# A change to a kernel

A Trainium2 kernel in raw Bass. Each change is traced through the code before it is run; then its result is given, and at the end why.

## The inputs

The reference program's inputs, by name, type and shape:

~~~text
x: float32 [6250, 512]
src: int32 [106250]
dst: int32 [106250]
edge_weight: float32 [106250]
L0_gnn_W_gcn: float32 [512, 128]
L0_gnn_b_gcn: float32 [128]
L0_gnn_W_fc: float32 [512, 128]
L0_gnn_b_fc: float32 [512]
L1_gnn_virt_h: float32 [1, 512]
L1_gnn_virt_edge_index: int32 [2, 1]
L1_gnn_Wq: float32 [512, 512]
L1_gnn_Wk: float32 [512, 512]
L1_gnn_Wv: float32 [512, 512]
L1_gnn_bn_gamma: float32 [512]
L1_gnn_bn_beta: float32 [512]
~~~

## The kernel

This version passes the check below. Parts that the changes do not touch are left out, as marked.

~~~python
import concourse.bass as bass
from concourse import mybir
from contextlib import ExitStack
# ... lines 4 to 33 stand in the diff
            engine.wait_ge(sem, (self.n + (1 - back)) * per)
    def wait_ring(self, engine, sems, per, back=0):
        if not self.fixed or self.turn - back >= 0:
            engine.wait_ge(sems[self.r], (self.turn + (1 - back)) * per)
def build_program(nc, x, src, dst, edge_weight, W_gcn, b_gcn, W_fc, b_fc, Wq, Wk, Wv, gamma, beta, out):
    N, D = x.shape
    E = src.shape[0]
    HID = W_gcn.shape[1]
    HEADS = 8
    DH = D // HEADS
    KT = D // P
    NB = -(-N // P)
    TAIL = N - (NB - 1) * P
# ... lines 47 to 52 stand in the diff
    NONE = NB * P
    assert (NONE + 1) * CHUNK < 1 << 24 and NG * P * CHUNK < 1 << 24
    assert HID == P and NS <= 512 and D == 512
    ctx = ExitStack()
    with ctx:
        def sb(name, shape, dt=f32):
            return ctx.enter_context(nc.sbuf_tensor(name, shape, dt))
        def sem(name):
            return ctx.enter_context(nc.semaphore(name))
# ... lines 62 to 64 left out
        kv_dram = dram("kv_rows", (NB * P, 2 * D))
        x1_dram = dram("x1_rows", (NB * P, D))
        h1_dram = dram("h1_rows", (NB * P, D))
        dst_padded = nc.dram_tensor("dst_padded", (NG * P, CHUNK), i32, kind="Internal").ap()
        ordered = [nc.dram_tensor(f"ordered_{n}", (NG * P * CHUNK, 1), i32, kind="Internal").ap()
                   for n in ("dst", "src", "weight")]
        att = sb("att", [P, (NB + 1) * AW])
        rows_of = sb("rows_of", [P, NS, 2], i32)
        dst_in_block = sb("dst_in_block", [P, NS, 2])
        weight_of = sb("weight_of", [P, NS, 2])
        row_number = sb("row_number", [P, 1])
# ... lines 76 to 93 stand in the diff
                self.at = at
            def take(self, *shape):
                n = 1
                for s in shape:
                    n *= s
                assert self.at + n <= ARENA, "arena"
                v = arena[:, self.at:self.at + n]
                self.at += n
                if len(shape) == 2:
                    v = v.rearrange("p (a b) -> p a b", a=shape[0])
# ... lines 104 to 128 stand in the diff
        onehotT = c.take(2, 2, P)
        message_at = c.take(RING, 2, AW)
        message = message_at.rearrange("p r t (h w) -> p r t h w", h=HEADS)
        product = c.take(2, 2, D)
        score = c.take(2, 2, HEADS)
        c = Carver()
# ... lines 135 to 137 left out
        recip_z = c.take(NB, HEADS)
# ... lines 139 to 143 left out
            def take(self, *shape, dt=f32):
                n = 1
                for s in shape:
                    n *= s
                v = att[:, self.at:self.at + n]
                self.at += n
                if dt != f32:
                    v = v.bitcast(dt)
                if len(shape) == 2:
                    v = v.rearrange("p (a b) -> p a b", a=shape[0])
                return v
# ... lines 155 to 162 left out
        block_f = c.take(NS)
# ... lines 164 to 169 left out
        later = c.take(NG, NS)
# ... lines 171 to 188 left out
        bank = ctx.enter_context(nc.psum_tensor("bank", [P, 8, 512], f32))
# ... lines 190 to 202 left out
        weights_in = sem("weights_in")
# ... lines 204 to 211 left out
        tables_ready = sem("tables_ready")
        fcT_in_psum = sem("fcT_in_psum")
        fcT_ready = sem("fcT_ready")
        w_qkv_in = sem("w_qkv_in")
        act_go = sem("act_go")
        pool_go = sem("pool_go")
        sp_go = sem("sp_go")
        vec_go = sem("vec_go")
        class NodeSems:
            def __init__(self, tag):
                self.x_in = [sem(f"{tag}_x_in{r}") for r in range(RING)]
                self.stats_done = sem(f"{tag}_stats_done")
                self.aggr_done = sem(f"{tag}_aggr_done")
                self.var_ready = sem(f"{tag}_var_ready")
                self.std_ready = sem(f"{tag}_std_ready")
                self.scale_ready = sem(f"{tag}_scale_ready")
                self.norm_ready = sem(f"{tag}_norm_ready")
                self.h_ready = sem(f"{tag}_h_ready")
                self.turned = sem(f"{tag}_turned")
                self.hT_ready = sem(f"{tag}_hT_ready")
# ... lines 232 to 248 stand in the diff
        index2_ready = sem("index2_ready")
        kv_gathered = [sem(f"kv_gathered{r}") for r in range(RING)]
        onehot_ready = sem("onehot_ready")
# ... lines 252 to 297 left out
        def node_rows(t, n):
            if isinstance(n, int):
                return t[n * P:min(N, (n + 1) * P), :] if t is x or t is out else t[n * P:(n + 1) * P, :]
            return t[bass.ds(n * P, P), :]
        def used(t, n, tile):
            if isinstance(n, int) and (t is x or t is out):
                return tile[0:min(P, N - n * P)]
            return tile
        def message_of(it, t):
            to = message[:, it.r, t, :, :]
            return (to[:, :, 0:DH], kv_in[:, it.r, t, D:2 * D].rearrange("p (h d) -> p h d", h=HEADS),
                    to[:, :, DH:DH + 1].broadcast_to([P, HEADS, DH]))
        def slot_column(table, it, t=None):
            flat = table[:, :, :].rearrange("p j t -> p (j t)")
            at, n = (it.n * 2, 2) if t is None else (it.n * 2 + t, 1)
# ... lines 313 to 318 stand in the diff
        @block.sync
        def _(sp):
            sp.wait_ge(padded, 4)
            loads.append(load_chunks(sp, dst_raw, dst, E) + load_chunks(sp, next_raw, dst[1:E], E - 1)
                         + load_chunks(sp, src_raw, src, E) + load_chunks(sp, w_rows, edge_weight, E))
            sp.dma_start(w_gcn[:, :, :], W_gcn.rearrange("(k p) n -> p k n", p=P)).then_inc(weights_in, 16)
# ... lines 325 to 330 stand in the diff
                    it.wait(sp, n0.h_ready, back=RING)
                    sp.sem_inc(sp_go, 1)
                    sp.dma_start(used(x, it.n, xt[:, it.r, :]), node_rows(x, it.n)).then_inc(n0.x_in[it.r], 16)
                it = Item(turn, place, -4, NB)
                if it.exists:
                    it.wait(sp, n0.evacuated)
# ... lines 337 to 372 stand in the diff
                it = Item(turn, place, 2, NB)
                if it.exists:
                    it.wait(sp, with_h, back=RING)
                    sp.sem_inc(sp_go, 1)
                    sp.dma_start(h1_in[:, it.r, :], node_rows(h1_dram, it.n)).then_inc(h1_back[it.r], 16)
            run_steps(sp, NB, 2, 0, step_h)
            def step_y(turn, place):
                it = Item(turn, place, 2, NB)
                if it.exists:
                    it.wait_ring(sp, y_stored, 16, back=1)
                    sp.sem_inc(sp_go, 1)
                    sp.dma_start(x1_in[:, it.r, :], node_rows(x1_dram, it.n)).then_inc(x1_back[it.r], 16)
                it = Item(turn, place, -1, NB)
                if it.exists:
                    it.wait(sp, y_ready)
                    sp.sem_inc(sp_go, 1)
                    sp.dma_start(node_rows(out, it.n), used(out, it.n, x1_in[:, it.r, :])).then_inc(y_stored[it.r], 16)
# ... lines 390 to 393 left out
        def _(pool):
# ... lines 395 to 409 left out
            with pool.If(unsorted > 0):
                pool.dma_start(dst_padded.rearrange("(g p) k -> p g k", p=P), dst_raw).then_inc(dst_stored, 16)
                pool.wait_ge(dst_stored, 16)
                with pool.Fori(0, NG * P) as row:
                    pool.wait_ge(row_read, row + 1)
                    pool.sem_inc(pool_go, 1)
                    pool.dma_start(row_raw, dst_padded[bass.ds(row, 1), :].broadcast_to([P, CHUNK])).then_inc(row_in, 16)
                pool.wait_ge(ranked, 1)
                with pool.Fori(0, NG * CHUNK) as col:
# ... lines 419 to 422 left out
                    pool.sem_inc(pool_go, 1)
                    for to, frm, out_sem in zip(ordered, staged[1:], column_out):
                        pool.indirect_dma_start(out=to, out_offset=bass.IndirectOffsetOnAxis(ap=staged[0], axis=0),
                                                in_=frm, in_offset=None).then_inc(out_sem, 16)
                    for out_sem in column_out:
                        pool.wait_ge(out_sem, col * 16 + 16)
                        pool.sem_inc(pool_go, 1)
                for to, frm in zip((dst_raw, src_raw, w_rows.bitcast(i32)), ordered):
                    pool.dma_start(to, frm.rearrange("(g p k) a -> p g (k a)", g=NG, p=P)).then_inc(reordered, 16)
                pool.wait_ge(reordered, 48)
            pool.sem_inc(edges_final, 1)
# ... lines 434 to 459 stand in the diff
                    in_offset=bass.IndirectOffsetOnAxis(ap=gather_rows[:, it.r, t:t + 1], axis=0),
                ).then_inc(kv_gathered[it.r], 16)
            def step2(turn, place):
                ahead = Item(turn, place, 3, NS)
                if ahead.exists:
                    ahead.wait(pool, index2_ready)
                    ahead.wait(pool, message1_ready, back=RING)
                    ahead.wait(pool, message0_ready, back=RING)
                    pool.sem_inc(pool_go, 1)
                    gather_kv(ahead, 0)
                it = Item(turn, place, 0, NS)
                if it.exists:
                    it.wait(pool, score_ready)
                    pool.sem_inc(pool_go, 1)
# ... lines 474 to 478 left out
                if it.exists:
                    it.wait(pool, weight_ready)
                    it.wait(pool, att_summed, back=RING)
                    nc.gpsimd.tensor_tensor(*message_of(it, 0), ALU.mult).then_inc(message0_ready, 1)
            run_steps(pool, NS, 3, 0, step2)
            pool.wait_ge(norm_in, 32)
            def bias2(turn, place):
                it = Item(turn, place, 1, NB)
                if it.exists:
                    it.wait_ring(pool, x1_back, 16)
                    nc.gpsimd.tensor_tensor(x1_in[:, it.r, :], x1_in[:, it.r, :], beta_b, ALU.add).then_inc(x1_biased, 1)
            run_steps(pool, NB, 1, 0, bias2)
        def node_act(act, s, turn, place):
            it = Item(turn, place, 0, NB)
            if it.exists:
                it.wait(act, s.var_ready)
                nc.scalar.activation(scale[:, it.r:it.r + 1], spread[:, it.r:it.r + 1], ACT.Sqrt).then_inc(s.std_ready, 1)
            it = Item(turn, place, -1, NB)
# ... lines 497 to 549 stand in the diff
                    it.wait_ring(act, kv_gathered, 32, back=1)
                    act.sem_inc(act_go, 1)
                    nc.scalar.activation(gather_rows[:, it.r, :], slot_column(rows_of, it),
                                         ACT.Copy).then_inc(index2_ready, 1)
                it = Item(turn, place, 1, NS)
                if it.exists:
                    it.wait(act, onehot_turned)
                    it.wait(act, queries_ready, back=2)
                    nc.scalar.activation(onehotT[:, it.r % 2, :, :], bank[:, 6 + it.r % 2, 0:CHUNK].rearrange(
                        "p (t e) -> p t e", t=2), ACT.Copy).then_inc(onehotT_ready, 1)
                it = Item(turn, place, 0, NS)
                if it.exists:
                    it.wait(act, clipped)
                    it.wait(act, att_summed, back=RING)
                    nc.scalar.activation(message[:, it.r, :, :, DH], score[:, it.r % 2, :, :], ACT.Exp,
                                         scale=DH ** -0.5).then_inc(weight_ready, 1)
                    it.wait(act, weight_ready)
                    for h in range(HEADS):
                        last = nc.scalar.activation(message[:, it.r, 1, h, 0:DH],
                                                    kv_in[:, it.r, 1, D + h * DH:D + (h + 1) * DH], ACT.Copy,
                                                    scale=message[:, it.r, 1, h, DH:DH + 1])
                    last.then_inc(message1_ready, 1)
            run_steps(act, NS, 4, 0, step2)
            def squares(turn, place):
# ... lines 574 to 576 left out
                act.sem_inc(act_go, 1)
                at = it.n * AW
# ... lines 579 to 582 left out
            nc.scalar.activation(scale_b, scale_b, ACT.Sqrt).then_inc(bn_std_ready, 1)
        def rank_edges(dve):
# ... lines 585 to 588 left out
            dve.sem_inc(row_read, 1)
            with dve.Fori(0, NG * P) as row:
# ... lines 591 to 593 left out
                dve.sem_inc(row_read, 1)
# ... lines 595 to 619 left out
            dve.sem_inc(ranked, 1)
        @block.vector
        def _(dve):
            steps = [0]
            def link(instruction):
                steps[0] += 1
# ... lines 626 to 633 stand in the diff
            nc.vector.tensor_tensor(falls, next_raw, dst_raw, ALU.is_lt).then_inc(order_counted, 1)
            dve.wait_ge(order_counted, 1)
            nc.vector.tensor_reduce(fall_count, falls.rearrange("p g k -> p (g k)"), AX.X, ALU.add).then_inc(order_counted, 1)
            dve.wait_ge(order_summed, 1)
            link(nc.vector.tensor_scalar(out_of_order[:, :], bank[0:1, 0, 0:1], 1.0, None, ALU.min))
            dve.sem_inc(order_known, 1)
            unsorted = dve.value_load(out_of_order[0:1, 0:1], min_val=0, max_val=1)
            with dve.If(unsorted > 0):
# ... lines 642 to 650 left out
            for g in range(NG):
                last = nc.vector.tensor_scalar(later[:, g, :], slot_no, chunk_end[:, g:g + 1], None, ALU.is_gt)
            last.then_inc(later_ready, 1)
            dve.wait_ge(chunk_counted, 1)
            link(nc.vector.tensor_copy(chunk_of, bank[:, 0, 0:NS]))
# ... lines 656 to 658 left out
            link(nc.vector.tensor_tensor(block_f, slot_no, chunk_of, ALU.subtract))
            nc.vector.tensor_scalar(block_base, block_f, float(P), None, ALU.mult)
# ... lines 661 to 666 stand in the diff
                nc.vector.tensor_copy(rows_of[:, :, t], bank[:, 3 + t, 0:NS])
                last = nc.vector.tensor_copy(weight_of[:, :, t], bank[:, 5 + t, 0:NS])
            last.then_inc(tables_ready, 1)
            dve.wait_ge(tables_ready, 1)
            dve.wait_ge(fcT_in_psum, 1)
            nc.vector.tensor_copy(w_fcT, bank[:, 7, :]).then_inc(fcT_ready, 1)
# ... lines 673 to 682 stand in the diff
                    dve.sem_inc(vec_go, 1)
                    nc.vector.bn_aggr(mean_var[:, it.r, :], stats[:, it.r, :]).then_inc(s.aggr_done, 1)
                    it.wait(dve, s.aggr_done)
                    nc.vector.tensor_scalar(spread[:, it.r:it.r + 1], mean_var[:, it.r, 1:2], LN_EPS, None,
                                            ALU.add).then_inc(s.var_ready, 1)
                it = Item(turn, place, -1, NB)
                if it.exists:
                    it.wait(dve, s.std_ready)
                    nc.vector.reciprocal(scale[:, it.r:it.r + 1], scale[:, it.r:it.r + 1]).then_inc(s.scale_ready, 1)
                    it.wait(dve, s.scale_ready)
                    nc.vector.scalar_tensor_tensor(shift[:, it.r:it.r + 1], mean_var[:, it.r, 0:1], -1.0,
                                                   scale[:, it.r:it.r + 1], ALU.mult, ALU.mult).then_inc(s.norm_ready, 1)
            def step0(turn, place):
                node_stats(n0, turn, place)
                it = Item(turn, place, -3, NB)
                if it.exists:
                    it.wait(dve, n0.projected)
                    it.wait_ring(dve, n0.stored, 16, back=1)
                    nc.vector.tensor_copy(xg_out[:, it.r, :], bank[:, 2 + it.r % 2, 0:HID]).then_inc(n0.evacuated, 1)
            run_steps(dve, NB, 0, 3, step0)
            sums = att[:, :].rearrange("p (b w) -> p b w", w=AW)
            nc.vector.memset(sums[:, :, D:AW], 0.0)
# ... lines 705 to 746 stand in the diff
                if it.exists:
                    it.wait(dve, weight_ready, back=2)
# ... lines 749 to 751 left out
                    nc.vector.tensor_tensor(product[:, it.r % 2, :, :], kv_in[:, it.r, :, 0:D], bank[:, 2 * (it.r % 2):2 * (it.r % 2) + 2, :],
                                            ALU.mult).then_inc(product_ready, 1)
                    it.wait(dve, product_ready)
                    nc.vector.tensor_reduce(score[:, it.r % 2, :, :].rearrange("p t h -> p (t h)"),
                                            product[:, it.r % 2, :, :].rearrange("p t (h d) -> p (t h) d", h=HEADS),
                                            AX.X, ALU.add).then_inc(score_ready, 1)
# ... lines 758 to 760 left out
                if it.exists:
# ... lines 762 to 765 left out
                    to = att[:, bass.ds(b * AW, AW)].rearrange("p (a w) -> p a w", a=2)
                    nc.vector.scalar_tensor_tensor(to, to, slot_scalar(same_block, it), bank[:, 4:6, 0:HALF],
                                                   ALU.mult, ALU.add).then_inc(att_added, 1)
# ... lines 769 to 783 left out
            def attend(turn, place):
# ... lines 785 to 789 left out
                nc.vector.tensor_tensor(part.rearrange("p (h d) -> p h d", h=HEADS), v, rz.unsqueeze(2).broadcast_to([P, HEADS, DH]), ALU.mult).then_inc(attended, 1)
                it.wait_ring(dve, h1_back, 16)
                it.wait(dve, attended)
                nc.vector.tensor_tensor(row(it), part, h1_in[:, it.r, :], ALU.add).then_inc(with_h, 1)
# ... lines 794 to 801 left out
            nc.vector.tensor_scalar(scale_b, bank[:, 1, :], 1.0 / N, BN_EPS, ALU.mult, ALU.add).then_inc(bn_var_ready, 1)
# ... lines 803 to 806 left out
            def finish(turn, place):
                it = Item(turn, place, 0, NB)
                nc.vector.tensor_tensor(row(it), row(it), scale_b, ALU.mult).then_inc(scaled, 1)
                it.wait(dve, scaled)
                it.wait(dve, x1_biased)
                nc.vector.tensor_tensor(x1_in[:, it.r, :], row(it), x1_in[:, it.r, :], ALU.add).then_inc(y_ready, 1)
            run_steps(dve, NB, 0, 0, finish)
        @block.tensor
        def _(pe):
            def turn_rows(s, it, to):
                for k in range(KT):
                    last = nc.tensor.transpose(to[:, k * P:(k + 1) * P], ht[:, it.r, k * P:(k + 1) * P], ident[:, :])
                last.then_inc(s.turned, 1)
            pe.wait_ge(order_counted, 2)
            nc.tensor.matmul(bank[:, 0, 0:1], ones[:, :], fall_count, start=True, stop=True).then_inc(order_summed, 1)
# ... lines 822 to 832 left out
            pe.wait_ge(weights_in, 64)
            for k in range(KT):
                last = nc.tensor.transpose(bank[:, 7, k * P:(k + 1) * P], w_fc_rows[:, k, :], ident[:, :])
            last.then_inc(fcT_in_psum, 1)
            pe.wait_ge(tables_ready, 1)
            def step0(turn, place):
                it = Item(turn, place, -1, NB)
                if it.exists:
                    it.wait(pe, n0.h_ready)
                    it.wait(pe, n0.hT_ready, back=2)
                    turn_rows(n0, it, bank[:, it.r % 2, :])
                it = Item(turn, place, -2, NB)
                if it.exists:
                    it.wait(pe, n0.hT_ready)
                    it.wait(pe, n0.evacuated, back=2)
                    for k in range(KT):
                        last = nc.tensor.matmul(bank[:, 2 + it.r % 2, 0:HID], hT[:, it.r % 2, k * P:(k + 1) * P],
# ... lines 850 to 893 stand in the diff
                    it.wait(pe, onehot_ready)
                    it.wait(pe, onehotT_ready, back=2)
                    for t in range(2):
                        last = nc.tensor.transpose(bank[:, 6 + it.r % 2, t * P:(t + 1) * P], onehot[:, it.r, t, :],
                                                   ident[:, :])
# ... lines 899 to 931 left out
            def sum_squares(turn, place):
# ... lines 933 to 937 left out
                last.then_inc(var_summed if it.fixed and it.n == NB - 1 else square_read, 1)
# ... lines 939 to 957 left out
~~~

## The check

Each version is built for the chip and then run in the instruction-level simulator with its race detector on. The run must end, and the outputs must be finite and agree with the reference within bounds. A version can fail by a data race, a semaphore race, a deadlock, NaN or inf, wrong values, a read of memory that it has not written, or a refusal by the build. The simulator fills memory that was never written with NaN and refuses most reads of bytes that still belong to an earlier tile. The race detector takes semaphore waits and drains, with what follows from them, as order. Queue order serves between TensorE's matmuls and transposes, except in the row-tile case below; on another engine it does not order a compute instruction's write after an earlier compute instruction's read, whatever the distance. It also counts as data races, when nothing orders them, two engines on one PSUM bank and 32-partition quadrant, reads included; two matmuls from different row tiles of one tiling mode into one bank and quadrant; and two Pool instructions in which different Q7 cores both read or both write the same 16 partitions, the cores being counted from each operand's start partition. A wait on an engine's compute instruction covers its earlier compute instructions. Most reads of SBUF or PSUM bytes last written under another tensor's name are refused, padding included.

## Change 1, to the kernel above

~~~diff
--- before.py
+++ after.py
@@ -4,30 +4,29 @@
 P = 128
 CHUNK = 2 * P
 RING = 4
+LONG = 8
 f32, i32 = mybir.dt.float32, mybir.dt.int32
 ALU = mybir.AluOpType
 ACT = mybir.ActivationFunctionType
 AX = mybir.AxisListType
 LN_EPS, BN_EPS, Z_EPS = 1e-5, 1e-5, 1e-6
 CLIP = 5.0
-def shifted(turn, place, by):
-    return turn + (place + by) // RING, (place + by) % RING
-def run_steps(engine, count, ahead, behind, step):
-    first = -(-(behind + RING) // RING)
-    last = max(first, (count - ahead) // RING)
-    for s in range(-ahead, RING * first if last > first else count + behind):
-        step(s // RING, s % RING)
+def run_steps(engine, count, ahead, behind, step, ring=RING):
+    first = -(-(behind + ring) // ring)
+    last = max(first, (count - 1 - ahead) // ring)
+    for s in range(-ahead, ring * first if last > first else count + behind):
+        step(s // ring, s % ring)
     if last > first:
         with engine.Fori(first, last) as turn:
-            for place in range(RING):
+            for place in range(ring):
                 step(turn, place)
-        for s in range(RING * last, count + behind):
-            step(s // RING, s % RING)
+        for s in range(ring * last, count + behind):
+            step(s // ring, s % ring)
 class Item:
-    def __init__(self, turn, place, by, count):
-        self.turn, self.r = shifted(turn, place, by)
+    def __init__(self, turn, place, by, count, ring=RING):
+        self.turn, self.r = turn + (place + by) // ring, (place + by) % ring
         self.fixed = isinstance(self.turn, int)
-        self.n = self.turn * RING + self.r
+        self.n = self.turn * ring + self.r
         self.exists = not self.fixed or 0 <= self.n < count
     def wait(self, engine, sem, back=0, per=1):
         if not self.fixed or self.n - back >= 0:
@@ -47,6 +46,7 @@
     NC = -(-E // CHUNK)
     NG = -(-NC // P)
     NS = NC + NB - 1
+    MODULUS = 1 << NB.bit_length()
     AW = D + HEADS
     HALF = AW // 2
     COLUMNS = 8
@@ -76,18 +76,19 @@
         out_of_order = sb("out_of_order", [1, 1], i32)
         same_block = sb("same_block", [P, NS])
         block_of = sb("block_of", [1, NS], i32)
+        finished = sb("finished", [1, NS], i32)
         column = sb("column", [P, P])
         ident = sb("ident", [P, P])
         ones = sb("ones", [P, P])
-        gather_rows = sb("gather_rows", [P, RING, 2], i32)
+        gather_rows = sb("gather_rows", [P, LONG, 2], i32)
         mean_var = sb("mean_var", [P, RING, 2])
         stats = sb("stats", [P, RING, 6])
         spread = sb("spread", [P, RING])
         scale = sb("scale", [P, RING])
         shift = sb("shift", [P, RING])
         eps_col = sb("eps_col", [P, 1])
-        AGG = NB * P
-        ARENA = AGG + KT * 3 * D + 2 * D + 2 * RING * D + 2 * D + 2 * 2 * D + RING * P + D
+        ARENA = 2 * RING * 2 * D + RING * 2 * P + 2 * 2 * P + RING * 2 * AW + 2 * 2 * D + 2 * 2 * HEADS
+        ARENA += P
         arena = sb("arena", [P, ARENA])
         class Carver:
             def __init__(self, at=0):
@@ -104,25 +105,28 @@
                 if len(shape) == 3:
                     v = v.rearrange("p (a b c) -> p a b c", a=shape[0], b=shape[1])
                 return v
+        w_gcn = sb("w_gcn", [P, KT, HID])
+        b_gcn_col = sb("b_gcn_col", [P, 1])
+        w_fc_rows = sb("w_fc_rows", [P, KT, HID])[:, :, :]
         c = Carver()
-        aggT = c.take(AGG)
         w_qkv = c.take(KT, 3 * D)
         w_fcT = c.take(D)
         bias_fc = c.take(D)
+        shared_at = c.at
         xt = c.take(RING, D)
         ht = c.take(RING, D)
         hT = c.take(2, D)
-        shared_at = c.at
-        kv_out = c.take(2, 2 * D)
-        hidden = c.take(RING, P)
+        xg_out = c.take(RING, HID)
         c = Carver(shared_at)
-        xg_out = c.take(RING, HID)
-        xg_in = c.take(RING, 2, HID)
-        onehot_w = c.take(RING, 2, P)
-        c = Carver(AGG)
-        w_gcn = sb("w_gcn", [P, KT, HID])
-        b_gcn_col = sb("b_gcn_col", [P, 1])
-        w_fc_rows = c.take(KT, HID)
+        xg_in = c.take(LONG, 2, HID)
+        onehot_w = c.take(LONG, 2, P)
+        block_sum = c.take(P)
+        hidden = c.take(P)
+        x_in = c.take(D)
+        x1 = c.take(D)
+        h1 = c.take(D)
+        h1T = c.take(D)
+        kv_out = c.take(2 * D)
         c = Carver()
         kv_in = c.take(RING, 2, 2 * D)
         onehot = c.take(RING, 2, P)
@@ -232,17 +236,30 @@
                 self.projected = sem(f"{tag}_projected")
                 self.evacuated = sem(f"{tag}_evacuated")
                 self.stored = [sem(f"{tag}_stored{r}") for r in range(RING)]
-        n0, n1 = NodeSems("n0"), NodeSems("n1")
+        n0 = NodeSems("n0")
+        turned = sem("turned")
+        projected = sem("projected")
+        h1_ready = sem("h1_ready")
+        h1T_ready = sem("h1T_ready")
+        x_back = sem("x_back")
+        x_with_bias = sem("x_with_bias")
+        x1_stats = sem("x1_stats")
+        x1_aggr = sem("x1_aggr")
+        x1_var_ready = sem("x1_var_ready")
+        x1_std_ready = sem("x1_std_ready")
+        x1_scale_ready = sem("x1_scale_ready")
+        x1_norm_ready = sem("x1_norm_ready")
+        v_evacuated = sem("v_evacuated")
+        kv_stored = sem("kv_stored")
+        kv_free = sem("kv_free")
         hidden_ready = sem("hidden_ready")
         fc_done = sem("fc_done")
-        x_biased = sem("x_biased")
         x1_ready = sem("x1_ready")
         q_evacuated = sem("q_evacuated")
         k_evacuated = sem("k_evacuated")
-        rows_stored = [sem(f"rows_stored{r}") for r in range(RING)]
-        att_cleared = sem("att_cleared")
+        rows_stored = sem("rows_stored")
         index_ready = sem("index_ready")
-        xg_gathered = [sem(f"xg_gathered{r}") for r in range(RING)]
+        xg_gathered = [sem(f"xg_gathered{r}") for r in range(LONG)]
         onehot_w_ready = sem("onehot_w_ready")
         summed = sem("summed")
         added = sem("added")
@@ -313,6 +330,11 @@
             return flat[:, at:at + n] if it.fixed else flat[:, bass.ds(at, n)]
         def slot_scalar(table, it):
             return table[:, it.n:it.n + 1] if it.fixed else table[:, bass.ds(it.n, 1)]
+        def slot_finish(engine, it):
+            at = finished[0:1, it.n:it.n + 1] if it.fixed else finished[0:1, bass.ds(it.n, 1)]
+            return engine.value_load(at, min_val=0, max_val=NB)
+        def before_last(blocks):
+            return nc.s_assert_within((blocks + (MODULUS - 1)) % MODULUS, 1, NB - 1)
         def slot_block(engine, it):
             at = block_of[0:1, it.n:it.n + 1] if it.fixed else block_of[0:1, bass.ds(it.n, 1)]
             return engine.value_load(at, min_val=0, max_val=NB - 1)
@@ -325,6 +347,9 @@
             sp.dma_start(w_fc_rows, W_fc.rearrange("(k p) n -> p k n", p=P)).then_inc(weights_in, 16)
             sp.dma_start(b_gcn_col[:, :], b_gcn.rearrange("(p a) -> p a", a=1)).then_inc(weights_in, 16)
             sp.dma_start(bias_fc, b_fc.rearrange("(a n) -> a n", a=1).broadcast_to([P, D])).then_inc(weights_in, 16)
+            for i, w in enumerate((Wq, Wk, Wv)):
+                sp.dma_start(w_qkv[:, :, i * D:(i + 1) * D],
+                             w.rearrange("(k p) n -> p k n", p=P)).then_inc(w_qkv_in, 16)
             def step0(turn, place):
                 it = Item(turn, place, 2, NB)
                 if it.exists:
@@ -337,36 +362,33 @@
                     sp.sem_inc(sp_go, 1)
                     sp.dma_start(node_rows(xg_dram, it.n), xg_out[:, it.r, :]).then_inc(n0.stored[it.r], 16)
             run_steps(sp, NB, 2, 4, step0)
-            sp.wait_ge(fcT_in_psum, 1)
-            for i, w in enumerate((Wq, Wk, Wv)):
-                sp.dma_start(w_qkv[:, :, i * D:(i + 1) * D],
-                             w.rearrange("(k p) n -> p k n", p=P)).then_inc(w_qkv_in, 16)
+            for r in range(RING):
+                sp.wait_ge(n0.stored[r], 16 * len(range(r, NB, RING)))
+            sp.sem_inc(kv_free, 1)
             def step1(turn, place):
-                it = Item(turn, place, 2, NB)
-                if it.exists:
-                    it.wait_ring(sp, rows_stored, 32, back=1)
+                it = Item(turn, place, 1, NB)
+                if it.exists:
+                    it.wait(sp, x1_ready, back=1)
                     sp.sem_inc(sp_go, 1)
-                    it.wait(sp, n1.h_ready, back=RING)
+                    sp.dma_start(used(x, it.n, x_in), node_rows(x, it.n)).then_inc(x_back, 16)
+                it = Item(turn, place, 0, NB)
+                if it.exists:
+                    it.wait(sp, h1_ready)
                     sp.sem_inc(sp_go, 1)
-                    sp.dma_start(used(x, it.n, xt[:, it.r, :]), node_rows(x, it.n)).then_inc(n1.x_in[it.r], 16)
+                    sp.dma_start(node_rows(x1_dram, it.n), x1).then_inc(rows_stored, 16)
+                    sp.dma_start(node_rows(h1_dram, it.n), h1).then_inc(rows_stored, 16)
                 it = Item(turn, place, -1, NB)
                 if it.exists:
-                    it.wait(sp, n1.h_ready)
-                    sp.sem_inc(sp_go, 1)
-                    sp.dma_start(node_rows(x1_dram, it.n), xt[:, it.r, :]).then_inc(rows_stored[it.r], 16)
-                    sp.dma_start(node_rows(h1_dram, it.n), ht[:, it.r, :]).then_inc(rows_stored[it.r], 16)
-                it = Item(turn, place, -4, NB)
-                if it.exists:
-                    it.wait(sp, n1.evacuated)
+                    it.wait(sp, v_evacuated)
                     sp.sem_inc(sp_go, 1)
                     it.wait(sp, k_evacuated)
                     sp.sem_inc(sp_go, 1)
-                    sp.dma_start(node_rows(kv_dram, it.n), kv_out[:, it.r % 2, :]).then_inc(n1.stored[it.r], 16)
-            sp.wait_ge(n0.h_ready, NB)
-            run_steps(sp, NB, 2, 4, step1)
+                    sp.dma_start(node_rows(kv_dram, it.n), kv_out).then_inc(kv_stored, 16)
+                    it.wait(sp, kv_stored, per=16)
+                    sp.sem_inc(kv_free, 1)
+            run_steps(sp, NB, 1, 1, step1)
             sp.wait_ge(att_added, NS)
-            for r in range(RING):
-                sp.wait_ge(rows_stored[r], 32 * len(range(r, NB, RING)))
+            sp.wait_ge(rows_stored, 32 * NB)
             sp.dma_start(gamma_b, gamma.rearrange("(a n) -> a n", a=1).broadcast_to([P, D])).then_inc(norm_in, 16)
             sp.dma_start(beta_b, beta.rearrange("(a n) -> a n", a=1).broadcast_to([P, D])).then_inc(norm_in, 16)
             def step_h(turn, place):
@@ -434,26 +456,18 @@
             for r in range(RING):
                 pool.wait_ge(n0.stored[r], 16 * len(range(r, NB, RING)))
             def gather0(turn, place):
-                it = Item(turn, place, 0, NS)
+                it = Item(turn, place, 0, NS, LONG)
                 it.wait(pool, index_ready)
-                it.wait(pool, summed, back=RING)
+                it.wait(pool, summed, back=LONG)
                 pool.sem_inc(pool_go, 1)
                 for t in range(2):
                     pool.indirect_dma_start(
                         out=xg_in[:, it.r, t, :], out_offset=None, in_=xg_dram,
                         in_offset=bass.IndirectOffsetOnAxis(ap=gather_rows[:, it.r, t:t + 1], axis=0),
                     ).then_inc(xg_gathered[it.r], 16)
-            run_steps(pool, NS, 0, 0, gather0)
-            pool.wait_ge(weights_in, 64)
-            def bias(turn, place):
-                it = Item(turn, place, 1, NB)
-                if it.exists:
-                    it.wait_ring(pool, n1.x_in, 16)
-                    nc.gpsimd.tensor_tensor(xt[:, it.r, :], xt[:, it.r, :], bias_fc, ALU.add).then_inc(x_biased, 1)
-            run_steps(pool, NB, 1, 0, bias)
-            for r in range(RING):
-                pool.wait_ge(n1.stored[r], 16 * len(range(r, NB, RING)))
-                pool.wait_ge(rows_stored[r], 32 * len(range(r, NB, RING)))
+            run_steps(pool, NS, 0, 0, gather0, LONG)
+            pool.wait_ge(kv_stored, 16 * NB)
+            pool.wait_ge(rows_stored, 32 * NB)
             def gather_kv(it, t):
                 pool.indirect_dma_start(
                     out=kv_in[:, it.r, t, :], out_offset=None, in_=kv_dram,
@@ -497,53 +511,56 @@
             if it.exists:
                 it.wait(act, s.norm_ready)
                 it.wait(act, s.turned, back=RING)
-                if s is n1:
-                    it.wait_ring(act, rows_stored, 32, back=1)
                 nc.scalar.activation(ht[:, it.r, :], xt[:, it.r, :], ACT.Relu, bias=shift[:, it.r:it.r + 1],
                                      scale=scale[:, it.r:it.r + 1]).then_inc(s.h_ready, 1)
             it = Item(turn, place, -2, NB)
             if it.exists:
                 it.wait(act, s.turned)
                 it.wait(act, s.projected, back=2)
-                nc.scalar.activation(hT[:, it.r % 2, :], bank[:, it.r % 2 if s is n0 else 1, :],
+                nc.scalar.activation(hT[:, it.r % 2, :], bank[:, it.r % 2, :],
                                      ACT.Copy).then_inc(s.hT_ready, 1)
         @block.scalar
         def _(act):
             run_steps(act, NB, 0, 2, lambda turn, place: node_act(act, n0, turn, place))
             act.wait_ge(tables_ready, 1)
-            def index0(turn, place):
-                it = Item(turn, place, 0, NS)
-                it.wait_ring(act, xg_gathered, 32, back=1)
+            act.wait_ge(weights_in, 64)
+            def attention_rows(count):
+                act.wait_ge(projected, count)
                 act.sem_inc(act_go, 1)
-                nc.scalar.activation(gather_rows[:, it.r, :], slot_column(rows_of, it), ACT.Copy).then_inc(index_ready, 1)
-            run_steps(act, NS, 0, 0, index0)
-            act.wait_ge(added, NS)
-            act.wait_ge(weights_in, 64)
-            def step1(turn, place):
-                it = Item(turn, place, 1, NB)
-                if it.exists:
-                    it.wait(act, fc_done, back=RING)
+                fixed = isinstance(count, int)
+                to = att[:, count * AW:count * AW + D] if fixed else att[:, bass.ds(count * AW, D)]
+                nc.scalar.activation(to,
+                                     bank[:, 4, :], ACT.Copy).then_inc(q_evacuated, 1)
+                act.wait_ge(kv_free, count)
+                nc.scalar.activation(kv_out[:, 0:D], bank[:, 5, :], ACT.Copy).then_inc(k_evacuated, 1)
+            def turned_rows(count):
+                act.wait_ge(turned, count)
+                nc.scalar.activation(h1T, bank[:, 3, :], ACT.Copy).then_inc(h1T_ready, 1)
+            def edges0(turn, place):
+                it = Item(turn, place, LONG, NS, LONG)
+                if it.exists:
+                    it.wait_ring(act, xg_gathered, 32, back=1)
                     act.sem_inc(act_go, 1)
-                    nc.scalar.activation(hidden[:, it.r, :], aggT[:, it.n * P:(it.n + 1) * P] if it.fixed
-                                         else aggT[:, bass.ds(it.n * P, P)], ACT.Identity,
-                                         bias=b_gcn_col[:, :]).then_inc(hidden_ready, 1)
-                node_act(act, n1, turn, place)
-                it = Item(turn, place, -4, NB)
-                if it.exists:
-                    it.wait(act, n1.projected)
-                    act.sem_inc(act_go, 1)
-                    at = (it.n + 1) * AW
-                    nc.scalar.activation(att[:, at:at + D] if it.fixed else att[:, bass.ds(at, D)],
-                                         bank[:, 2 + 3 * (it.r % 2), :], ACT.Copy).then_inc(q_evacuated, 1)
-                    if not it.fixed or it.n >= 2:
-                        two = Item(turn, place, -6, NB)
-                        two.wait_ring(act, n1.stored, 16)
-                    nc.scalar.activation(kv_out[:, it.r % 2, 0:D], bank[:, 3 + 3 * (it.r % 2), :],
-                                         ACT.Copy).then_inc(k_evacuated, 1)
-            run_steps(act, NB, 1, 4, step1)
-            for r in range(RING):
-                act.wait_ge(n1.stored[r], 16 * len(range(r, NB, RING)))
-                act.wait_ge(rows_stored[r], 32 * len(range(r, NB, RING)))
+                    nc.scalar.activation(gather_rows[:, it.r, :], slot_column(rows_of, it), ACT.Copy).then_inc(index_ready, 1)
+                it = Item(turn, place, -1, NS, LONG)
+                if it.exists:
+                    blocks = slot_finish(act, it)
+                    with act.If(blocks > 0):
+                        it.wait(act, added)
+                        nc.scalar.activation(hidden, block_sum, ACT.Identity, bias=b_gcn_col[:, :]).then_inc(hidden_ready, 1)
+                        with act.If(blocks > 1):
+                            turned_rows(before_last(blocks))
+                        act.wait_ge(x1_var_ready, blocks)
+                        nc.scalar.activation(scale[:, 0:1], spread[:, 0:1], ACT.Sqrt).then_inc(x1_std_ready, 1)
+                        act.wait_ge(x1_norm_ready, blocks)
+                        nc.scalar.activation(h1, x1, ACT.Relu, bias=shift[:, 0:1], scale=scale[:, 0:1]).then_inc(h1_ready, 1)
+                        with act.If(blocks > 1):
+                            attention_rows(before_last(blocks))
+            run_steps(act, NS, LONG, 1, edges0, LONG)
+            turned_rows(NB)
+            attention_rows(NB)
+            act.wait_ge(kv_stored, 16 * NB)
+            act.wait_ge(rows_stored, 32 * NB)
             def step2(turn, place):
                 it = Item(turn, place, 4, NS)
                 if it.exists:
@@ -626,8 +643,7 @@
                 instruction.then_inc(vec, 1)
                 dve.wait_ge(vec, steps[0])
             nc.vector.memset(ones[:, :], 1.0)
-            nc.vector.memset(row_number[:, :], 0.0)
-            link(nc.vector.memset(aggT, 0.0))
+            link(nc.vector.memset(row_number[:, :], 0.0))
             dve.wait_ge(iotas, 6)
             nc.vector.tensor_scalar(ident[:, :], column[:, :], partition_no, None, ALU.is_equal).then_inc(consts_ready, 1)
             dve.wait_ge(edges_in, 16 * loads[0])
@@ -661,6 +677,10 @@
             nc.vector.tensor_copy(block_of[:, :], block_f[0:1, :])
             nc.vector.memset(same_block[:, 0:1], 0.0)
             link(nc.vector.tensor_tensor(same_block[:, 1:NS], block_f[:, 1:NS], block_f[:, 0:NS - 1], ALU.is_equal))
+            block_row, same_row, ends_row = block_f[0:1, :], same_block[0:1, :], later[0:1, 0, 0:NS]
+            nc.vector.memset(ends_row[:, NS - 1:NS], 1.0)
+            link(nc.vector.tensor_scalar(ends_row[:, 0:NS - 1], same_row[:, 1:NS], -1.0, 1.0, ALU.mult, ALU.add))
+            link(nc.vector.scalar_tensor_tensor(finished[:, :], block_row, 1.0, ends_row, ALU.add, ALU.mult))
             dve.wait_ge(tables_in_psum, 1)
             for t in range(2):
                 nc.vector.tensor_tensor(dst_in_block[:, :, t], bank[:, 1 + t, 0:NS], block_base, ALU.subtract)
@@ -673,10 +693,7 @@
             def node_stats(s, turn, place):
                 it = Item(turn, place, 0, NB)
                 if it.exists:
-                    if s is n0:
-                        it.wait_ring(dve, s.x_in, 16)
-                    else:
-                        it.wait(dve, x1_ready)
+                    it.wait_ring(dve, s.x_in, 16)
                     it.wait(dve, s.h_ready, back=RING)
                     nc.vector.bn_stats(stats[:, it.r, :], xt[:, it.r, :]).then_inc(s.stats_done, 1)
                     it.wait(dve, s.stats_done)
@@ -705,42 +722,59 @@
             link(nc.vector.memset(sums[:, 0:1, 0:D], 0.0))
             for r in range(RING):
                 dve.wait_ge(n0.stored[r], 16 * len(range(r, NB, RING)))
+            link(nc.vector.memset(block_sum, 0.0))
+            dve.wait_ge(weights_in, 64)
+            def first_residual(blocks):
+                dve.wait_ge(x_back, blocks * 16)
+                nc.vector.tensor_tensor(x_in, x_in, bias_fc, ALU.add).then_inc(x_with_bias, 1)
+                with dve.If(blocks > 1):
+                    dve.wait_ge(rows_stored, before_last(blocks) * 32)
+                    dve.sem_inc(vec_go, 1)
+                dve.wait_ge(x_with_bias, blocks)
+                dve.sem_inc(vec_go, 1)
+                dve.wait_ge(fc_done, blocks)
+                nc.vector.tensor_tensor(x1, x_in, bank[:, 2, :], ALU.add).then_inc(x1_ready, 1)
+                dve.wait_ge(x1_ready, blocks)
+                nc.vector.bn_stats(stats[:, 0, :], x1).then_inc(x1_stats, 1)
+                dve.wait_ge(x1_stats, blocks)
+                dve.sem_inc(vec_go, 1)
+                nc.vector.bn_aggr(mean_var[:, 0, :], stats[:, 0, :]).then_inc(x1_aggr, 1)
+                dve.wait_ge(x1_aggr, blocks)
+                nc.vector.tensor_scalar(spread[:, 0:1], mean_var[:, 0, 1:2], LN_EPS, None, ALU.add).then_inc(x1_var_ready, 1)
+                dve.wait_ge(x1_std_ready, blocks)
+                nc.vector.reciprocal(scale[:, 0:1], scale[:, 0:1]).then_inc(x1_scale_ready, 1)
+                dve.wait_ge(x1_scale_ready, blocks)
+                nc.vector.scalar_tensor_tensor(shift[:, 0:1], mean_var[:, 0, 0:1], -1.0, scale[:, 0:1],
+                                               ALU.mult, ALU.mult).then_inc(x1_norm_ready, 1)
+            def values_out(count):
+                dve.wait_ge(kv_free, count)
+                dve.sem_inc(vec_go, 1)
+                dve.wait_ge(projected, count)
+                nc.vector.tensor_copy(kv_out[:, D:2 * D], bank[:, 6, :]).then_inc(v_evacuated, 1)
             def edges0(turn, place):
-                it = Item(turn, place, 1, NS)
-                if it.exists:
-                    it.wait(dve, summed, back=RING)
+                it = Item(turn, place, 3, NS, LONG)
+                if it.exists:
+                    it.wait(dve, summed, back=LONG)
                     for t in range(2):
                         last = nc.vector.tensor_scalar(onehot_w[:, it.r, t, :], column[:, :],
                                                        slot_column(dst_in_block, it, t), slot_column(weight_of, it, t),
                                                        ALU.is_equal, ALU.mult)
                     last.then_inc(onehot_w_ready, 1)
-                it = Item(turn, place, -1, NS)
-                if it.exists:
-                    b = slot_block(dve, it)
+                it = Item(turn, place, -1, NS, LONG)
+                if it.exists:
+                    blocks = slot_finish(dve, it)
                     it.wait(dve, summed)
                     it.wait(dve, added, back=1)
-                    to = aggT[:, bass.ds(b * P, P)]
-                    nc.vector.tensor_tensor(to, to, bank[:, it.r % 2, 0:P], ALU.add).then_inc(added, 1)
-            run_steps(dve, NS, 1, 1, edges0)
-            def step1(turn, place):
-                it = Item(turn, place, 0, NB)
-                if it.exists:
-                    it.wait(dve, fc_done)
-                    it.wait(dve, x_biased)
-                    nc.vector.tensor_tensor(xt[:, it.r, :], xt[:, it.r, :], bank[:, 0, :], ALU.add).then_inc(x1_ready, 1)
-                node_stats(n1, turn, place)
-                it = Item(turn, place, -4, NB)
-                if it.exists:
-                    it.wait(dve, n1.projected)
-                    if not it.fixed or it.n >= 2:
-                        two = Item(turn, place, -6, NB)
-                        two.wait_ring(dve, n1.stored, 16)
-                    nc.vector.tensor_copy(kv_out[:, it.r % 2, D:2 * D],
-                                          bank[:, 4 + 3 * (it.r % 2), :]).then_inc(n1.evacuated, 1)
-            run_steps(dve, NB, 0, 4, step1)
-            for r in range(RING):
-                dve.wait_ge(n1.stored[r], 16 * len(range(r, NB, RING)))
-                dve.wait_ge(rows_stored[r], 32 * len(range(r, NB, RING)))
+                    nc.vector.scalar_tensor_tensor(block_sum, block_sum, slot_scalar(same_block, it),
+                                                   bank[:, it.r % 2, 0:P], ALU.mult, ALU.add).then_inc(added, 1)
+                    with dve.If(blocks > 0):
+                        first_residual(blocks)
+                        with dve.If(blocks > 1):
+                            values_out(before_last(blocks))
+            run_steps(dve, NS, 3, 1, edges0, LONG)
+            values_out(NB)
+            dve.wait_ge(kv_stored, 16 * NB)
+            dve.wait_ge(rows_stored, 32 * NB)
             def step2(turn, place):
                 b = None
                 it = Item(turn, place, 0, NS)
@@ -850,44 +884,44 @@
                                                 w_gcn[:, k, :], start=(k == 0), stop=(k == KT - 1))
                     last.then_inc(n0.projected, 1)
             run_steps(pe, NB, 0, 2, step0)
-            def edges0(turn, place):
-                it = Item(turn, place, 0, NS)
-                it.wait_ring(pe, xg_gathered, 32)
-                it.wait(pe, onehot_w_ready)
-                it.wait(pe, added, back=2)
-                for t in range(2):
-                    last = nc.tensor.matmul(bank[:, it.r % 2, 0:P], xg_in[:, it.r, t, :], onehot_w[:, it.r, t, :],
-                                            start=(t == 0), stop=(t == 1))
-                last.then_inc(summed, 1)
-            run_steps(pe, NS, 0, 0, edges0)
+            pe.wait_ge(n0.hT_ready, NB)
+            pe.wait_ge(n0.evacuated, NB)
             pe.wait_ge(fcT_ready, 1)
             pe.wait_ge(w_qkv_in, 48)
-            def step1(turn, place):
-                it = Item(turn, place, 1, NB)
-                if it.exists:
-                    it.wait(pe, hidden_ready)
-                    it.wait(pe, x1_ready, back=1)
-                    nc.tensor.matmul(bank[:, 0, :], hidden[:, it.r, :], w_fcT, start=True, stop=True).then_inc(fc_done, 1)
-                it = Item(turn, place, -2, NB)
-                if it.exists:
-                    it.wait(pe, n1.h_ready)
-                    it.wait(pe, n1.hT_ready, back=1)
-                    turn_rows(n1, it, bank[:, 1, :])
-                it = Item(turn, place, -3, NB)
-                if it.exists:
-                    it.wait(pe, n1.hT_ready)
-                    it.wait(pe, q_evacuated, back=2)
-                    it.wait(pe, k_evacuated, back=2)
-                    it.wait(pe, n1.evacuated, back=2)
-                    for i in range(3):
-                        for k in range(KT):
-                            last = nc.tensor.matmul(bank[:, 2 + 3 * (it.r % 2) + i, :], hT[:, it.r % 2, k * P:(k + 1) * P],
-                                                    w_qkv[:, k, i * D:(i + 1) * D], start=(k == 0), stop=(k == KT - 1))
-                    last.then_inc(n1.projected, 1)
-            run_steps(pe, NB, 1, 3, step1)
+            def project(count):
+                pe.wait_ge(h1_ready, count)
+                for k in range(KT):
+                    last = nc.tensor.transpose(bank[:, 3, k * P:(k + 1) * P], h1[:, k * P:(k + 1) * P], ident[:, :])
+                last.then_inc(turned, 1)
+                pe.wait_ge(h1T_ready, count)
+                for i in range(3):
+                    for k in range(KT):
+                        last = nc.tensor.matmul(bank[:, 4 + i, :], h1T[:, k * P:(k + 1) * P],
+                                                w_qkv[:, k, i * D:(i + 1) * D], start=(k == 0), stop=(k == KT - 1))
+                last.then_inc(projected, 1)
+            def edges0(turn, place):
+                it = Item(turn, place, 0, NS, LONG)
+                if it.exists:
+                    it.wait_ring(pe, xg_gathered, 32)
+                    it.wait(pe, onehot_w_ready)
+                    it.wait(pe, added, back=2)
+                    for t in range(2):
+                        last = nc.tensor.matmul(bank[:, it.r % 2, 0:P], xg_in[:, it.r, t, :], onehot_w[:, it.r, t, :],
+                                                start=(t == 0), stop=(t == 1))
+                    last.then_inc(summed, 1)
+                it = Item(turn, place, -1, NS, LONG)
+                if it.exists:
+                    blocks = slot_finish(pe, it)
+                    with pe.If(blocks > 0):
+                        pe.wait_ge(hidden_ready, blocks)
+                        nc.tensor.matmul(bank[:, 2, :], hidden, w_fcT, start=True, stop=True).then_inc(fc_done, 1)
+                        with pe.If(blocks > 1):
+                            project(before_last(blocks))
+            run_steps(pe, NS, 0, 1, edges0, LONG)
+            project(NB)
             pe.wait_ge(q_evacuated, NB)
             pe.wait_ge(k_evacuated, NB)
-            pe.wait_ge(n1.evacuated, NB)
+            pe.wait_ge(v_evacuated, NB)
             def step2(turn, place):
                 it = Item(turn, place, 1, NS)
                 if it.exists:
~~~

### Trace

1. The hunks in order:
   - `run_steps` and `Item` take a `ring`, and `last` becomes `(count - 1 - ahead) // ring`.
   - `MODULUS`, the `finished` table, `gather_rows` with LONG=8 places and a smaller `ARENA` are added.
   - The carve is new: `w_qkv`, `w_fcT`, `bias_fc`, then xt/ht/hT/xg_out overlaid by xg_in, onehot_w and single buffers `block_sum, hidden, x_in, x1, h1, h1T, kv_out`.
   - `n1` gives way to single semaphores, and `slot_finish` and `before_last` appear.
   - SP loads `w_qkv` early and has a new `step1` with `kv_free`. Pool gathers over ring 8, and its bias pass is gone.
   - Act, DVE and PE merge the second node phase into the edge loop, under `If(blocks > 0)`. PSUM banks are 0/1 sums, 2 fc, 3 transposes, 4/5/6 q/k/v.

2. Space. `ARENA` is 8192+1024+512+4160+2048+32+128 = 16096 floats. The first phase ends at 7168+2048+2048+1024+512 = 12800. The edge phase ends at 7168+2048+2048+128+128+4·512+1024 = 14592. The attention phase ends at 15968. All fit. The last carve is partly left out.

3. Overlay. Is `xg_in` written over `xt` too early? Pool, SP and DVE each wait for every `n0.stored[r]`. That implies evacuated, projected, hT copied, turned and `h_ready`, so all readers of xt, ht, hT and xg_out are finished. Act writes `hidden` after `added`, which is after DVE's wait. `kv_in` lands over `w_qkv` only after `kv_stored` 16·NB and `rows_stored` 32·NB, which follow every projection.

4. `finished`. `ends_row` lies in `later`; its reader's result is behind `dve.wait_ge(chunk_counted, 1)`. With `same_row` linked, `ends_row` is 1 at a block's last slot. Slot s has block s − chunk_of. The NS = NC+NB−1 slots advance either chunk or block, so each block has a slot and `blocks` reads 1, 2, …, NB. The last slot NS−1 gives NB. PE and act wait `tables_ready` before loading it. `before_last(b)` = (b + M − 1) mod M = b − 1.

5. Loop bounds. With `last = (count-1-ahead)//ring`, dynamic trips reach item count−2 at most, so the partial last block is always fixed and `used` trims it. Rows of `x_in` past the tail keep the preceding block's finite data.

6. `block_sum`: DVE updates it in place behind `it.wait(dve, added, back=1)`, and the first slot of a block multiplies by `same_block`=0. Act reads it for `hidden`; DVE's next write follows `fc_done`, hence `hidden_ready`. This is ordered.

7. Single buffers.
   - `x_in`: SP reloads item n after `x1_ready` ≥ n, which is the last read.
   - `x1` and `h1`: DVE waits `rows_stored` at (b−1)·32, and only one block's pair is in flight, so the count is exact. Act's `h1` also follows `turned_rows(b-1)`, so PE has read the old one.
   - `h1T`: act's write at count c waits `turned` c, a PE instruction after the matmuls of c−1.
   - `kv_out`: `kv_free` starts at 1 and rises after each completed store.

8. Deadlock, b=1 then b=2. SP loads x0; PE does fc 1; DVE gives `x1_ready` 1; act gives `h1_ready` 1; SP loads x1 and stores block 0's rows. At b=2 PE does fc 2, then `project(1)`, which needs `h1_ready` 1 and act's `turned_rows(1)`; both are reachable. DVE's residual 2 needs `rows_stored` 32, already issued. SP's kv store 0 needs `q/k/v` of count 1, done at b=2 after h1. SP's next wait, `x1_ready` 2, comes earlier in the chain. Gather-ahead needs slot n−8 summed. No cycle appears.

9. PSUM banks 0/1: `added, back=2` precedes each PE rewrite. Bank 2: the next fc follows `hidden_ready`, which follows `added` and so the earlier DVE read. Bank 3: PE waited `h1T_ready` in the preceding `project`.

10. Banks 4–6: what stops `project(c)` overwriting count c−1 before evacuation? `project` waits only `h1_ready` and `h1T_ready`. In the middle, `project(c)` stands at blocks = c+1, after `pe.wait_ge(hidden_ready, blocks)`. Act produced that after `attention_rows(c-1)` and after waiting `added` for the block's last slot. DVE issued that `added` after its `values_out(c-1)`, so bank 6 is covered too. Middle trips are ordered.

11. The last trip, `project(NB)`, stands after the loop. No further slot exists, so no further `hidden_ready` or `added` comes between. PE has waited `hidden_ready` NB, whose `added` precedes DVE's block-NB work. It then waits `h1_ready` NB, which depends on `x1_norm_ready` NB. On DVE the order is:
    - `first_residual(blocks)`, which ends with `x1_norm_ready` NB;
    - then `values_out(before_last(blocks))`, that is `values_out(NB-1)`, reading `bank[:, 6, :]`.
    
    So `h1_ready` NB does not cover that read.

12. Does `h1T_ready` NB cover it? Act runs `attention_rows(NB-1)`, then `turned_rows(NB)`. Its waits are `projected` NB−1, `kv_free` NB−1 and `turned` NB. `kv_free` = NB−1 means NB−2 kv stores are complete, hence `v_evacuated` NB−2 only. Reads of banks 4 and 5 for NB−1 are covered by act's own order, but DVE's read of bank 6 is not. PE waits `v_evacuated` NB only after `project(NB)`. So the `i == 2` matmuls into bank 6 and DVE's `tensor_copy(kv_out[:, D:2 * D], bank[:, 6, :])` have no order between them. The Trainium skill's page on PSUM states that a TensorE write and a VectorE read on one bank and quadrant are not arbitrated and must be semaphore-guarded.

13. Remaining: PE's `step2` banks follow the q/k/v waits; `gather_rows` reuse in `step2` follows all gathers through `rows_stored`. New operands are legal: Pool touches no PSUM, and the DVE operations take one PSUM input each.

14. Forecast: the only fault found is the unguarded bank 6 at the tail, where PE's last projection can meet DVE's read of block NB−2's values. It needs no unusual data, only NB ≥ 2, and the race detector should report it whatever the timing. Expected failure: a data race.

Verdict before the run: it fails with a data race (chance of passing: 7 in 100).

### Result

The version failed with a data race.

~~~text
PsumBankConflict: PSUM bank conflict (core 0): PE WRITE(bank) and the earlier DVE READ(bank) both use PSUM bank 6, partitions 0-31, and nothing orders them: the earlier instruction is DVE instruction #2115 and engine PE is only synchronized with DVE instructions through #2114.
Prior Instruction I-7789 : DVE TensorCopy wait:S[projected]>=R[DVE_tmp_7777] out=[dt.float32@arena_set+14080:[[16096, 128], [1, 512]]] in=[dt.float32@bank_set+3072:[[4096, 128], [1, 512]]]  update:S[v_evacuated]++1
Current Instruction I-10608 :  PE Matmult out=[dt.float32@bank_set+3072:[[4096, 128], [1, 512]]] in=[dt.float32@arena_set+1024:[[16096, 128], [1, 512]], dt.float32@arena_set+13056:[[16096, 128], [1, 128]]] start_tensor_calc=True stop_tensor_calc=False tile_size=(128, 128) tile_position=(0, 0) 
~~~

## Trying a fix

Steps 11 and 12 found this fault. DVE #2115 is `values_out(NB-1)` reading bank 6 (bank_set+3072) into arena 14080, the V half of `kv_out`. PE's `Matmult` is `project(NB)` with i = 2, k = 0: `h1T` at 13056, `w_qkv` at 1024.

~~~diff
--- before.py
+++ after.py
@@ -919,4 +919,5 @@
                             project(before_last(blocks))
             run_steps(pe, NS, 0, 1, edges0, LONG)
+            pe.wait_ge(v_evacuated, NB - 1)
             project(NB)
             pe.wait_ge(q_evacuated, NB)
~~~

The wait counts the bank 6 copy of `values_out(NB-1)`. Its increment NB follows `projected` NB, hence this wait, so the count is exact. That copy needs only `projected` NB-1 and `kv_free` NB-1, neither behind `project(NB)`, so no cycle forms. Banks 4 and 5 are covered by `h1T_ready`, the middle trips by `hidden_ready`. What remains is a second fault hidden in the left-out attention phase or in the single buffers; recounting the latter shows none. Chance of passing: 86 in 100.

The patched version passed the check.

The run confirms that the one wait before `project(NB)` cures the fault and that the middle trips need none; the patched version was not run on a chip. Beyond the need, it also holds back the last transposes into bank 3. The forecast's "needs only" omits that `values_out(NB-1)` stands after `first_residual(blocks)` on DVE, with its waits on `fc_done` and `x1_std_ready` NB; those are not behind `project(NB)` either.

## Why change 1 failed

The deciding rule is in the check's text and the Trainium skill's PSUM page: two engines on one bank and quadrant must be guarded. Before the change, `it.wait(pe, n1.evacuated, back=2)` did so. The hazard is real on a chip. Whether the accesses would overlap is not run: act's `attention_rows(NB-1)` also waits for `kv_free` NB−1 and runs two copies before PE's matmuls, so DVE may finish first.

The trace in hindsight. Steps 11 and 12 decided it, and they hold. Step 10's clearing of the middle trips holds too: the patched version adds no wait inside the loop and passed. Step 2's sum of 16096 matches the message's row length. Step 4 rests partly on left-out lines for the `chunk_counted` order and the slot-to-block table. The failing run does not test the deadlock argument of step 8 to the end, but the patched version, with the same waits and one more, ran to the end.

To carry over. When a software pipeline's last stage is peeled out after the loop, check which loop-carried waits no longer stand in front of it, and for each PSUM bank name the wait that covers the previous reader on every reading engine.
